# A change to a kernel

A Trainium2 kernel in Tile for eight cores. Each change is traced through the code before it is run; then its result is given, and at the end why.

## The inputs

From the reference program:

~~~python
kernel_name = 'mk_prb_d1_jaxref_r2_8f5806'
_drawn_inputs = setup_float32
def setup_float32(seed: int=0):
    np.random.seed(seed)
    _w = jnp.asarray
    def _L0_attn_setup():
        import jax, jax.numpy as jnp
        import numpy as np
        D_MODEL = 512
        N_HEADS = 64
        D_HEAD = D_MODEL // N_HEADS
        B = 2
        S = 1024
        def _xavier(key, fan):
            lim = np.sqrt(6.0 / (2 * fan)).astype(np.float32)
            return jax.random.uniform(key, (fan, fan), dtype=jnp.float32, minval=-lim, maxval=lim)
        key = jax.random.key(0)
        ks = jax.random.split(key, 9)
        blim = 1.0 / np.sqrt(D_MODEL)
        def bias(k):
            return jax.random.uniform(k, (D_MODEL,), dtype=jnp.float32, minval=-blim, maxval=blim)
        return {'x': jax.random.normal(ks[0], (B, S, D_MODEL), dtype=jnp.float32), 'Wq': _xavier(ks[1], D_MODEL), 'bq': bias(ks[2]), 'Wk': _xavier(ks[3], D_MODEL), 'bk': bias(ks[4]), 'Wv': _xavier(ks[5], D_MODEL), 'bv': bias(ks[6]), 'Wo': _xavier(ks[7], D_MODEL), 'bo': jnp.zeros((D_MODEL,), dtype=jnp.float32), 'beta': jnp.zeros((1,), dtype=jnp.float32)}
    _L0_attn_in = _L0_attn_setup()
    def _L0_ffn_setup():
        import jax, jax.numpy as jnp
        import numpy as np
        FP8_MAX = 448.0
        key = jax.random.key(0)
        k_x, k_w, k_b = jax.random.split(key, 3)
        B, S, IN, OUT = (4, 4096, 512, 512)
        x = jax.random.normal(k_x, (B, S, IN), dtype=jnp.float32)
        w_fp32 = jax.random.normal(k_w, (OUT, IN), dtype=jnp.float32)
        weight_fp8 = w_fp32.astype(jnp.float8_e4m3fn).astype(jnp.float32)
        bias = jax.random.normal(k_b, (OUT,), dtype=jnp.float32)
        input_scale = jnp.ones((1,), dtype=jnp.float32)
        weight_scale = jnp.ones((1,), dtype=jnp.float32)
        return {'x': x, 'weight_fp8': weight_fp8, 'bias': bias, 'input_scale': input_scale, 'weight_scale': weight_scale}
    _L0_ffn_in = _L0_ffn_setup()
    _d = {'L0_attn_x': _L0_attn_in['x'], 'L0_attn_Wq': _L0_attn_in['Wq'], 'L0_attn_bq': _L0_attn_in['bq'], 'L0_attn_Wk': _L0_attn_in['Wk'], 'L0_attn_bk': _L0_attn_in['bk'], 'L0_attn_Wv': _L0_attn_in['Wv'], 'L0_attn_bv': _L0_attn_in['bv'], 'L0_attn_Wo': _L0_attn_in['Wo'], 'L0_attn_bo': _L0_attn_in['bo'], 'L0_attn_beta': _L0_attn_in['beta'], 'L0_ffn_weight_fp8': _L0_ffn_in['weight_fp8'], 'L0_ffn_bias': _L0_ffn_in['bias'], 'L0_ffn_input_scale': _L0_ffn_in['input_scale'], 'L0_ffn_weight_scale': _L0_ffn_in['weight_scale']}
    _x0 = _d['L0_attn_x']
    _d['L0_attn_x'] = jax.random.normal(jax.random.fold_in(jax.random.key(0), 1), (4, 2048, 512), dtype=_x0.dtype)
    del _x0
    return _d
def setup_float32(seed=0):
    import zlib
    import numpy as np
    out = dict(_drawn_inputs(seed))
    spreads = {'L0_attn_bo': (0.0, 0.8)}
    factors = {'L0_attn_Wq': 8.0,
     'L0_attn_bq': 24.819,
     'L0_attn_Wk': 8.0,
     'L0_attn_bk': 27.858,
     'L0_attn_Wv': 8.0,
     'L0_attn_bv': 8.0,
     'L0_attn_Wo': 8.0}
    for name, (base, spread) in spreads.items():
        noise = np.random.default_rng([zlib.crc32(name.encode()), seed]).standard_normal(out[name].shape)
        drawn = base * np.exp(spread * noise) if base else spread * noise
        out[name] = jnp.asarray(drawn.astype(out[name].dtype))
    for name, factor in factors.items():
        out[name] = (out[name] * factor).astype(out[name].dtype)
    return out
def setup_inputs():
    return {k: jnp.asarray(v).astype(jnp.bfloat16) for k, v in setup_float32(0).items()}
~~~

## The kernel

This version passes the check below.

~~~python
import numpy as np
import concourse.bass as bass
from concourse import mybir
from concourse.libnrt import (
    PhysicalAddress,
    get_dma_mask_from_physical,
    logical_to_physical_core_id,
)
BF = mybir.dt.bfloat16
F32 = mybir.dt.float32
OP = mybir.AluOpType
AF = mybir.ActivationFunctionType
ET = mybir.EngineType
AX = mybir.AxisListType
U16 = mybir.dt.uint16
def input_shard_spec():
    return {"L0_attn_x": (("core_a", "core_b"), "hbm", None)}
def _consts():
    p = np.arange(128)
    t = np.zeros((128, 748), np.float32)
    head = (p[:, None] // 8) % 4
    t[:, 0:4] = head == np.arange(4)[None]
    t[:, 4:76] = (p[:, None] // 8) % 8 == (np.arange(72) // 9)[None]
    t[:, 76:108] = np.arange(32)[None] >= (p[:, None] % 32)
    t[:, 108:236] = np.eye(128)
    t[:, 236:748] = -1.0 * ((p[:, None] % 64) == (np.arange(512) // 8)[None])
    return t
def _peer(arm, rank):
    core = arm.logical - arm.logical % 8 + rank
    phys = logical_to_physical_core_id(core, arm.node_id_4)
    pa = PhysicalAddress.from_phys(phys, node_id=arm.node_id_4)
    return pa, get_dma_mask_from_physical(arm.pa.phys, pa.phys)
def _mask_between(arm, src, dst):
    base = arm.logical - arm.logical % 8
    s = logical_to_physical_core_id(base + src, arm.node_id_4)
    d = logical_to_physical_core_id(base + dst, arm.node_id_4)
    return get_dma_mask_from_physical(s, d)
def kernel(tc, ins, outs):
    from contextlib import ExitStack
    nc = tc.nc
    x = ins["L0_attn_x"]
    W = {n: ins["L0_attn_W" + n] for n in "qkvo"}
    W["f"] = ins["L0_ffn_weight_fp8"]
    out = outs[0]
    NB = 8
    V, A, G, PE = nc.vector, nc.scalar, nc.gpsimd, nc.tensor
    def bc(ap, shape):
        return ap.broadcast_to(shape)
    es = ExitStack()
    with es:
        P1 = es.enter_context(tc.tile_pool(name="p1", bufs=1))
        PW = es.enter_context(tc.tile_pool(name="pw", bufs=1, space=bass.MemoryType.PSUM))
        PS = es.enter_context(tc.tile_pool(name="ps", bufs=4, space=bass.MemoryType.PSUM))
        PO = es.enter_context(tc.tile_pool(name="po", bufs=3, space=bass.MemoryType.PSUM))
        ph1 = ExitStack()
        R1 = ph1.enter_context(tc.tile_pool(name="r1", bufs=1))
        R2 = ph1.enter_context(tc.tile_pool(name="r2", bufs=2))
        R3 = ph1.enter_context(tc.tile_pool(name="r3", bufs=3))
        x_sb = P1.tile([128, NB, 512], BF, name="x_sb")
        xr = x.rearrange("o (b p) d -> p (o b) d", p=128)
        WT = {n: (R1 if n == "o" else P1).tile([128, 4, 512], BF, name="wt_" + n) for n in "kqvfo"}
        wo = P1.tile([128, 4, 512], BF, name="wo")
        def load_x(pr):
            nc.sync.dma_start(x_sb[:, 2 * pr : 2 * pr + 2, :], xr[:, 2 * pr : 2 * pr + 2, :])
        def load_w(n):
            nc.sync.dma_start_transpose(WT[n][:], W[n][:, :])
        load_x(0)
        load_w("k")
        load_x(1)
        load_w("q")
        table = nc.inline_tensor(_consts(), name="ctab")
        cst = P1.tile([128, 748], BF, name="cst")
        G.dma_start(cst[:], table[:])
        mask4 = P1.tile([128, 4], F32, name="mask4")
        smask = cst[:, 4:76]
        causal = cst[:, 76:108]
        ident = cst[:, 108:236]
        headneg = cst[:, 236:748]
        scal = P1.tile([128, 4], BF, name="scal")
        for i, n in enumerate(("L0_attn_beta", "L0_ffn_input_scale", "L0_ffn_weight_scale")):
            nc.scalar.dma_start(scal[:, i : i + 1], ins[n][:].unsqueeze(0).broadcast_to([128, 1]))
        rows = R1.tile([1, 3, 512], BF, name="rows")
        for i, n in enumerate("kqv"):
            nc.scalar.dma_start(rows[:, i, :], ins["L0_attn_b" + n][:].unsqueeze(0))
        rbc = R1.tile([128, 2, 512], BF, name="rbc")
        for i, n in enumerate(("L0_attn_bo", "L0_ffn_bias")):
            nc.scalar.dma_start(rbc[:, i, :], ins[n][:].unsqueeze(0).broadcast_to([128, 512]))
        be = P1.tile([128, 1], F32, name="be")
        A.activation(be[:], scal[:, 0:1], AF.Exp)
        sw = P1.tile([128, 1], F32, name="sw")
        V.tensor_tensor(sw[:], scal[:, 1:2], scal[:, 2:3], OP.mult)
        rin = P1.tile([128, 1], F32, name="rin")
        V.reciprocal(rin[:], scal[:, 1:2])
        V.tensor_copy(mask4[:], cst[:, 0:4])
        ones = P1.tile([1, 128], BF, name="ones")
        V.memset(ones[:], 1.0)
        mhalf = P1.tile([128, 2], F32, name="mhalf")
        G.memset(mhalf[:], -0.5)
        mone = P1.tile([128, 64], F32, name="mone")
        G.memset(mone[:], -1.0)
        vbd = []
        for i in range(2):
            t = P1.tile([128, 2, 4, 4, 144], BF, name=f"vbd{i}")
            G.memset(t[:].bitcast(F32), 0.0)
            vbd.append(t)
        carry = P1.tile([128, 4, 72], BF, name="carry")
        G.memset(carry[:], 0.0)
        recv = P1.tile([128, 7, NB, 512], BF, name="recv")
        out_sb = x_sb
        mv = P1.tile([128, NB, 2], F32, name="mv")
        st6 = P1.tile([128, NB, 6], F32, name="st6")
        rstd = P1.tile([128, NB], F32, name="rstd")
        vep = P1.tile([128, NB], F32, name="vep")
        rsy = P1.tile([128, NB], F32, name="rsy")
        nmy = P1.tile([128, NB], F32, name="nmy")
        MAG = float(1.5 * 2 ** 14)
        xnT, xqT, qT, kT = {}, {}, {}, {}
        def norm(pr):
            bs = slice(2 * pr, 2 * pr + 2)
            xn = R2.tile([128, 2, 512], BF, name="xn")
            for b in (2 * pr, 2 * pr + 1):
                V.bn_stats(st6[:, b, :], x_sb[:, b, :])
                V.bn_aggr(mv[:, b, :], st6[:, b, :])
            V.tensor_scalar(vep[:, bs], mv[:, bs, 1], 1e-5, None, OP.add)
            G.tensor_tensor(rstd[:, bs], vep[:, bs], mhalf[:], OP.pow)
            for j, b in enumerate((2 * pr, 2 * pr + 1)):
                V.tensor_scalar(xn[:, j, :], x_sb[:, b, :], mv[:, b, 0:1], rstd[:, b : b + 1], OP.subtract, OP.mult)
            V.memset(xn[:, :, 0:1], 1.0)
            xnT[pr] = R2.tile([128, 2, 4, 128], BF, name="xnT")
            nc.sync.dma_start_transpose(xnT[pr][:].rearrange("p b k t -> p (b k) t"), xn[:].rearrange("p b d -> p (b d)"))
        def quant(pr):
            bs = slice(2 * pr, 2 * pr + 2)
            xq = R2.tile([128, 2, 512], BF, name="xq")
            y = R2.tile([128, 2, 512], F32, name="y")
            u = R2.tile([128, 2, 512], U16, name="u")
            V.tensor_scalar(rsy[:, bs], rstd[:, bs], rin[:], None, OP.mult)
            V.scalar_tensor_tensor(nmy[:, bs], mv[:, bs, 0], -1.0, rsy[:, bs], OP.mult, OP.mult)
            for j, b in enumerate((2 * pr, 2 * pr + 1)):
                A.activation(y[:, j, :], x_sb[:, b, :], AF.Identity, bias=nmy[:, b : b + 1], scale=rsy[:, b : b + 1])
            hi = y[:].rearrange("p b d -> p (b d)").bitcast(U16).rearrange("p (n two) -> p n two", two=2)[:, :, 1]
            V.tensor_scalar(u[:].rearrange("p b d -> p (b d)"), hi, 8.0, None, OP.add)
            V.tensor_scalar(xq[:].bitcast(U16), u[:], 0xFFF0, None, OP.bitwise_and)
            V.tensor_scalar(xq[:], xq[:], MAG, MAG, OP.add, OP.subtract)
            V.tensor_scalar(xq[:], xq[:], 448.0, -448.0, OP.min, OP.max)
            xqT[pr] = P1.tile([128, 2, 4, 128], BF, name=f"xqT{pr}")
            nc.sync.dma_start_transpose(xqT[pr][:].rearrange("p b k t -> p (b k) t"), xq[:].rearrange("p b d -> p (b d)"))
        def fold(i, n):
            ps = PS.tile([128, 512], F32, name="s")
            PE.matmul(ps[:], ones[:], WT[n][0:1, 0, :], start=True, stop=True)
            wb = R2.tile([128, 512], BF, name="wb")
            A.copy(wb[:], ps[:])
            V.tensor_tensor(WT[n][:], WT[n][:], bc(wb[:].unsqueeze(1), [128, 4, 512]), OP.subtract)
            G.tensor_copy(WT[n][0:1, 0, :], rows[:, i, :])
        def proj(pool, name, n, b):
            ps = pool.tile([128, 512], F32, name=name)
            for k in range(4):
                PE.matmul(ps[:], xnT[b // 2][:, b % 2, k, :], WT[n][:, k, :], start=(k == 0), stop=(k == 3), skip_group_check=True)
            return ps
        v_sb = P1.tile([128, NB, 4, 16, 9], BF, name="v_sb")
        srun = P1.tile([128, NB + 1, 4, 72], BF, name="srun")
        sloc = P1.tile([128, NB, 4, 3, 72], BF, name="sloc")
        G.memset(srun[:, 0, :, :], 0.0)
        run = PO.tile([128, 4, 72], F32, name="o")
        kx, qx = {}, {}
        def softmaxes(b):
            pr, j = b // 2, b % 2
            if j == 0:
                kx[pr] = R2.tile([128, 2, 512], BF, name="kx")
                qx[pr] = R2.tile([128, 2, 512], BF, name="qx")
            kps = proj(PS, "s", "k", b)
            qps = proj(PS, "s", "q", b)
            m = R3.tile([128, 128], BF, name="m")
            V.tensor_reduce(m[:, 0:64], kps[:].rearrange("p (h d) -> p h d", d=8), AX.X, OP.max)
            V.tensor_reduce(m[:, 64:128], qps[:].rearrange("p (h d) -> p h d", d=8), AX.X, OP.max)
            mps = PS.tile([128, 128], BF, name="s")
            PE.transpose(mps[:], m[:], ident)
            mT = R3.tile([128, 128], BF, name="mT")
            A.copy(mT[:], mps[:])
            PE.matmul(kps[:], mT[0:64, :], headneg[0:64, :], start=False, stop=True, skip_group_check=True)
            PE.matmul(qps[:], mT[64:128, :], headneg[64:128, :], start=False, stop=True, skip_group_check=True)
            A.activation(kx[pr][:, j, :], kps[:], AF.Exp, scale=be[:])
            A.activation(qx[pr][:, j, :], qps[:], AF.Exp, scale=be[:])
            k3 = kx[pr][:, j, :].rearrange("p (h d) -> p h d", d=8)
            z4 = R2.tile([128, 64, 4], F32, name="z4")
            z2 = R2.tile([128, 64, 2], F32, name="z2")
            z1 = R2.tile([128, 16, 4], F32, name="z1")
            G.tensor_tensor(z4[:], k3[:, :, 0:4], k3[:, :, 4:8], OP.add)
            G.tensor_tensor(z2[:], z4[:, :, 0:2], z4[:, :, 2:4], OP.add)
            G.tensor_tensor(z1[:].rearrange("p a h -> p (a h)"), z2[:, :, 0], z2[:, :, 1], OP.add)
            G.tensor_tensor(v_sb[:, b, :, :, 8], z1[:].rearrange("p a h -> p h a"), mone[:].rearrange("p (h a) -> p h a", a=16), OP.pow)
        def values(b):
            vps = PW.tile([128, 64, 8], F32, name="w")
            for k in range(4):
                PE.matmul(vps[:].rearrange("p (h a) d -> p h a d", h=4), xnT[b // 2][:, b % 2, k, :], WT["v"][:, k, :].rearrange("p (a h d) -> p h a d", h=4, d=8), start=(k == 0), stop=(k == 3))
            vv = v_sb[:, b, :, :, :].rearrange("p h a e -> p (h a) e")
            V.tensor_tensor(vv[:, :, 0:8], vps[:], bc(vv[:, :, 8:9], [128, 64, 8]), OP.mult)
        def states(b):
            pr, jb = b // 2, b % 2
            loc = [PO.tile([128, 2, 3, 72], F32, name="o") for _ in range(2)]
            for g in range(4):
                for j in range(4):
                    n = 32 * j + 32
                    for u in range(2):
                        a = 4 * g + 2 * u
                        rr = slice(64 * u, 64 * u + 64)
                        dst = loc[g // 2][rr, g % 2, j, :] if j < 3 else run[rr, g, :]
                        st = (j == 0 and g % 2 == 0) if j < 3 else (b == 0 and g == 0)
                        PE.matmul(dst.rearrange("p (i h e) -> p i h e", i=2, h=4), kx[pr][0:n, jb, 32 * a : 32 * a + 64], v_sb[0:n, b, :, a : a + 2, :].rearrange("p h i e -> p i h e"), start=st, stop=True, skip_group_check=True)
            for gp in range(2):
                V.tensor_tensor(sloc[:, b, 2 * gp : 2 * gp + 2, :, :].rearrange("p g j e -> p (g j) e"), loc[gp][:].rearrange("p g j e -> p (g j) e"), bc(smask.unsqueeze(1), [128, 6, 72]), OP.mult)
            V.tensor_tensor(srun[:, b + 1, :, :], run[:], bc(smask.unsqueeze(1), [128, 4, 72]), OP.mult)
        def flip(pr):
            for d, s, nm in ((kT, kx, "kT"), (qT, qx, "qT")):
                d[pr] = P1.tile([128, 2, 4, 128], BF, name=f"{nm}{pr}")
                nc.sync.dma_start_transpose(d[pr][:].rearrange("p b k t -> p (b k) t"), s[pr][:].rearrange("p b d -> p (b d)"))
        def fill(pr):
            t = vbd[pr % 2]
            for j in range(4):
                for h in range(4):
                    nc.sync.dma_start(
                        t[32 * h : 32 * h + 32, :, j, h, :],
                        v_sb[32 * j : 32 * j + 32, 2 * pr : 2 * pr + 2, h, :, :].rearrange("p b a e -> p b (a e)"),
                    )
        norm(0)
        fold(0, "k")
        fold(1, "q")
        load_w("v")
        load_x(2)
        load_x(3)
        norm(1)
        fold(2, "v")
        crow = P1.tile([128, 512], F32, name="crow")
        for pr in range(4):
            for b in (2 * pr, 2 * pr + 1):
                softmaxes(b)
            if pr == 0:
                load_w("f")
                load_w("o")
                V.tensor_scalar(WT["f"][:], WT["f"][:], sw[:], None, OP.mult)
                G.tensor_tensor(crow[:], rbc[:, 0, :], rbc[:, 1, :], OP.add)
            if pr + 2 < 4:
                norm(pr + 2)
            for b in (2 * pr, 2 * pr + 1):
                values(b)
                states(b)
            if pr == 1:
                for g in range(4):
                    for i in range(4):
                        q = 2 * (g % 2) + i % 2
                        nc.sync.dma_start(wo[32 * q : 32 * q + 32, 2 * (i // 2) + g // 2, :], WT["o"][32 * i : 32 * i + 32, g, :])
            flip(pr)
            quant(pr)
            if pr < 2:
                fill(pr)
            for b in (2 * pr, 2 * pr + 1):
                G.tensor_tensor(x_sb[:, b, :], x_sb[:, b, :], crow[:], OP.add)
        xc = x_sb
        cc = es.enter_context(tc.collective(replica_groups=[list(range(8))], shared_outs=[carry[:], recv[:]], sems=9))
        for arm in tc.SwitchCoreId([ET.Pool], n=128):
            r = arm.logical % 8
            if r % 2 == 0:
                pa, m = _peer(arm, r + 1)
                cc.remote_dma(carry[:], srun[:, NB, :, :], remote_sem=cc.sems[0], pid=pa.pnc, routing_id=pa.rid, dma_engine_mask=m)
            else:
                cc.wait_inc(cc.sems[0], bin(_mask_between(arm, r - 1, r)).count("1"), acquire=[carry[:]])
        ph1.close()
        Q2 = es.enter_context(tc.tile_pool(name="q2", bufs=2, reuse_waits="tile"))
        outf = out.rearrange("n (h b p) d -> n h p b d", p=128, b=NB)
        pts = {}
        def scores(b):
            pr, pj = b // 2, b % 2
            kbd = Q2.tile([128, 16, 4, 32], BF, name="kbd")
            for h in range(4):
                V.tensor_scalar(kbd[:, :, h, :], kT[pr][:, pj, :, :].rearrange("p g (j s) -> p (g j) s", s=32), mask4[:, h : h + 1], None, OP.mult)
            sc = [PS.tile([128, 16, 32], F32, name="s") for _ in range(4)]
            for g in range(4):
                for j in range(4):
                    for i in range(4):
                        rr = slice(32 * i, 32 * i + 32)
                        PE.matmul(sc[i][:, 4 * g + j, :], kbd[rr, 4 * g + j, :, :].rearrange("p h s -> p (h s)"), qT[pr][rr, pj, g, 32 * j : 32 * j + 32], start=True, stop=True)
            pts[b] = [Q2.tile([128, 16, 32], BF, name=f"pt{i}") for i in range(4)]
            cm = bc(causal.unsqueeze(1), [128, 16, 32])
            V.tensor_tensor(pts[b][0][:], sc[0][:], cm, OP.mult)
            for i in range(1, 4):
                A.copy(pts[b][i][:], sc[i][:])
                V.tensor_tensor(pts[b][i][:], pts[b][i][:], cm, OP.mult)
        def attend(b):
            pr, pj = b // 2, b % 2
            sb = Q2.tile([128, 4, 72], BF, name="sb")
            V.tensor_tensor(sb[:], srun[:, b, :, :], carry[:], OP.add)
            ob = [PO.tile([128, 4, 2, 36], F32, name="o") for _ in range(2)]
            for g in range(4):
                for u in range(2):
                    rr = slice(64 * u, 64 * u + 64)
                    PE.matmul(ob[u][:, g, :, :].rearrange("p i e -> p (i e)"), qT[pr][rr, pj, g, :], sb[rr, g, :], start=(g == 0), stop=False, skip_group_check=True)
            for g in range(4):
                for j in range(1, 4):
                    for u in range(2):
                        rr = slice(64 * u, 64 * u + 64)
                        cs = slice(32 * j, 32 * j + 32)
                        PE.matmul(ob[u][cs, g, :, :].rearrange("p i e -> p (i e)"), qT[pr][rr, pj, g, cs], sloc[rr, b, g, j - 1, :], start=False, stop=False, skip_group_check=True, tile_position=(64 * u, 32 * j))
            for i in range(4):
                for g in range(4):
                    a = 4 * g + i
                    for j in range(4):
                        PE.matmul(ob[i // 2][32 * j : 32 * j + 32, g, i % 2, :].rearrange("p (h e) -> p h e", e=9), pts[b][i][:, 4 * g + j, :], vbd[pr % 2][:, pj, j, :, 9 * a : 9 * a + 9], start=False, stop=True, skip_group_check=True)
            o_sb = Q2.tile([128, 4, 128], BF, name="o_sb")
            for u in range(2):
                rd = Q2.tile([128, 32], F32, name="rd")
                of = ob[u][:].rearrange("p g i (h e) -> p (g i h) e", e=9)
                V.reciprocal(rd[:], of[:, :, 8])
                V.tensor_tensor(o_sb[:, 2 * u : 2 * u + 2, :].rearrange("p k (q d) -> p (k q) d", d=8), of[:, :, 0:8], bc(rd[:].unsqueeze(2), [128, 32, 8]), OP.mult)
            return o_sb
        def finish(b, o_sb):
            pr, pj = b // 2, b % 2
            fo = PW.tile([128, 512], F32, name="w")
            for k in range(4):
                PE.matmul(fo[:], xqT[pr][:, pj, k, :], WT["f"][:, k, :], start=(k == 0), stop=False)
            tps = PO.tile([128, 4, 128], BF, name="o")
            for g in range(4):
                PE.transpose(tps[:, g, :], o_sb[:, g, :], ident)
            oT = Q2.tile([128, 4, 128], BF, name="oT")
            A.copy(oT[:], tps[:])
            for k in range(4):
                PE.matmul(fo[:], oT[:, k, :], wo[:, k, :], start=False, stop=(k == 3))
            V.tensor_tensor(out_sb[:, b, :], fo[:], xc[:, b, :], OP.add)
        def ship(b):
            for arm in tc.SwitchCoreId([ET.Pool, ET.SP], n=128):
                r = arm.logical % 8
                if r:
                    pa, m = _peer(arm, 0)
                    cc.remote_dma(recv[:, r - 1, b, :], out_sb[:, b, :], remote_sem=cc.sems[1 + b], pid=pa.pnc, routing_id=pa.rid, dma_engine_mask=m)
                else:
                    n = sum(bin(_mask_between(arm, s, 0)).count("1") for s in range(1, 8))
                    nc.sync.dma_start(outf[0, 0, :, b, :], out_sb[:, b, :])
                    cc.wait_inc(cc.sems[1 + b], n, acquire=[recv[:, :, b, :]])
                    for s in range(1, 8):
                        nc.sync.dma_start(outf[s // 2, s % 2, :, b, :], recv[:, s - 1, b, :])
        es.enter_context(tc.manual_schedule(engines={ET.PE}))
        scores(0)
        for b in range(NB):
            o_sb = attend(b)
            if b + 1 < NB:
                scores(b + 1)
            finish(b, o_sb)
            if b in (1, 3):
                fill(2 + b // 2)
            ship(b)
~~~

## The check

Each version is built for the chip and then run in the instruction-level simulator with its race detector on. The run must end, and the outputs must be finite and agree with the reference within bounds. A version can fail by a data race, a semaphore race, a deadlock, NaN or inf, wrong values, a read of memory that it has not written, or a refusal by the build. The simulator fills memory that was never written with NaN and refuses most reads of bytes that still belong to an earlier tile. Tile gives a tile its slot at its first write; tiles of one tag take their slots in the order in which the code first writes them, while other ready work may be reordered; a deadlock over slots is found when the kernel is built.

## Change 1, to the kernel above

~~~diff
--- before.py
+++ after.py
@@ -96,8 +96,6 @@
         V.memset(ones[:], 1.0)
         mhalf = P1.tile([128, 2], F32, name="mhalf")
         G.memset(mhalf[:], -0.5)
-        mone = P1.tile([128, 64], F32, name="mone")
-        G.memset(mone[:], -1.0)
         vbd = []
         for i in range(2):
             t = P1.tile([128, 2, 4, 4, 144], BF, name=f"vbd{i}")
@@ -187,7 +185,7 @@
             G.tensor_tensor(z4[:], k3[:, :, 0:4], k3[:, :, 4:8], OP.add)
             G.tensor_tensor(z2[:], z4[:, :, 0:2], z4[:, :, 2:4], OP.add)
             G.tensor_tensor(z1[:].rearrange("p a h -> p (a h)"), z2[:, :, 0], z2[:, :, 1], OP.add)
-            G.tensor_tensor(v_sb[:, b, :, :, 8], z1[:].rearrange("p a h -> p h a"), mone[:].rearrange("p (h a) -> p h a", a=16), OP.pow)
+            V.reciprocal(v_sb[:, b, :, :, 8], z1[:].rearrange("p a h -> p h a"))
         def values(b):
             vps = PW.tile([128, 64, 8], F32, name="w")
             for k in range(4):
~~~

### Trace

1. Hunk 1 removes the tile `mone` ([128, 64] F32, pool P1, 256 bytes per partition) and its `G.memset(mone[:], -1.0)`. Hunk 2 replaces the GpSimd `tensor_tensor` with `OP.pow` on `z1` and `mone` by `V.reciprocal(v_sb[:, b, :, :, 8], z1[:].rearrange("p a h -> p h a"))`. It touches `z1` (R2, bufs=2, tag z1), column 8 of `v_sb[:, b]`, and no PSUM bank, semaphore or pool size other than P1, which shrinks.

2. Are there other readers of `mone`? The only printed use was the `OP.pow` line, and that line is gone. `mhalf`, used by `norm`, is a separate tile and its memset stays. No name is left dangling.

3. Is the arithmetic the same? The old line computes z1 ** -1.0, and the new one 1/z1. `z1` is [128, 16, 4] F32. It is filled through `z1[:].rearrange("p a h -> p (a h)")`, so z1[p, a, h] is the sum of eight exponentials for head 4a+h. The rearranged input has shape [128, 4, 16] with strides 1 and 4 elements. The output `v_sb[:, b, :, :, 8]` has shape [128, 4, 16] as (h, a), with strides 144 and 9 elements. Both walk h then a, so element (h, a) receives 1/z1[a, h], exactly as before. The old `mone` was constant, so its own ordering carried nothing.

4. Are the operands legal? Input F32 in SBUF, output BF in SBUF, both starting at partition 0 over 128 partitions. The output starts at element b·576+8, byte offset 1152b+16, which is aligned to two bytes. The Vector engine computes in fp32 and converts on write. The kernel already has `V.reciprocal(rd[:], of[:, :, 8])` with a strided input, and its output there is F32; here the output is BF. Could a low-precision check refuse a bf16 reciprocal? Such a check concerns accumulation, and a reciprocal sums nothing along the free dimension; each element is written once. The instruction has a single SBUF tensor input, so the different-quadrant hazard of two inputs cannot arise.

5. Can z1 be zero or overflow? Each group of eight has its maximum subtracted through `headneg` before `AF.Exp`, with `be` = exp(beta) = 1 because beta is zero. The maximum is rounded to bf16 in `m`, so the top exponent is near 0 and may be off by a rounding of the maximum. The largest term stays well away from zero unless the maximum is enormous, and the old pow took the same z1. The reciprocal is finite wherever the pow was.

6. Now the new cross-engine order. Trip b=0: GpSimd writes `z4`, `z2`, `z1`; the Vector engine reads `z1`. These are Tile tiles, and Tile draws the read-after-write edge and its semaphore. `tc.manual_schedule(engines={ET.PE})` comes later, just before `scores(0)`, and names PE only, so it does not cover this stretch. Trip b=2 takes the z1 slot of b=0: its release depends on the Vector read, so the GpSimd write waits. Trip b=7 uses the slot of b=5 in the same way.

7. Can that wait form a cycle? In `softmaxes(b)` the Vector reciprocal waits on GpSimd z1, which waits on z4's read of `kx`, written by ScalarE `AF.Exp`, which waits on the PE matmul fed by `mT`, fed by the Vector `tensor_reduce` earlier in code order. Every edge points backward in code. The following `values(b)` on the Vector engine already waited for column 8 from GpSimd. Slots are first written in code order, so no tag gains an inverted order.

8. Readers of column 8: `values(b)` reads `vv[:, :, 8:9]` as `bc(vv[:, :, 8:9], [128, 64, 8])` and writes `vv[:, :, 0:8]`. Formerly this was a GpSimd to Vector dependency; now writer and reader are both on the Vector engine. The Trainium skill's Vector engine page warns that the pipeline flush does not make a same-engine read-after-write safe, so a semaphore is needed. Tile tracks the access to `v_sb` and supplies it. `states(b)` reads `v_sb[0:n, b, ...]` on PE and `fill` reads it by DMA; both dependencies are tracked through the same tile, and now carry a Vector tick.

9. Does accuracy shift? The Vector reciprocal is an iterative divide according to the Vector engine page; rounding to bf16 dominates. The normaliser also feeds both values and the denominator column, so a last-bit change cancels in part.

10. Space: P1 loses 256 bytes and nothing grows. Weighing all: no fault was found. The riskiest access is the bf16 write of `v_sb[:, b, :, :, 8]` by `V.reciprocal`; its order is closed by `vv[:, :, 0:8]` following on a tracked tile, and its shape by the matching "p h a" rearrangement. The forecast is a pass, with a small residue for a builder rule on a bf16 reciprocal.

Verdict before the run: it passes the check (chance of passing: 91 in 100).

### Result

The version was refused by the build.

~~~text
ValueError: Not accumulating in float32! This might be a precision bug. Fix or silence `with nc.allow_low_precision(reason=...):`
~~~

## Trying a fix

The message is a refusal at build time: an instruction that the builder wants in float32 does not have it. It prints no line, so the place is likely the one line that the change adds, `V.reciprocal(v_sb[:, b, :, :, 8], ...)`. `z1` is F32, but `v_sb` is BF, so this reciprocal has a BF output. Step 4 raised this rule and set it aside because nothing is summed; the builder evidently does not exempt a reciprocal. The other two reciprocals, into `rin` and `rd`, write F32 tiles and stood in the passing version. A repair can supply an F32 output for the reciprocal and leave the narrowing to a plain copy. Writing back into `z1` needs no further tile, and nothing else reads the old sums. Silencing the check would leave the fault.

~~~diff
--- before.py
+++ after.py
@@ -186,5 +186,6 @@
             G.tensor_tensor(z2[:], z4[:, :, 0:2], z4[:, :, 2:4], OP.add)
             G.tensor_tensor(z1[:].rearrange("p a h -> p (a h)"), z2[:, :, 0], z2[:, :, 1], OP.add)
-            V.reciprocal(v_sb[:, b, :, :, 8], z1[:].rearrange("p a h -> p h a"))
+            V.reciprocal(z1[:], z1[:])
+            V.tensor_copy(v_sb[:, b, :, :, 8], z1[:].rearrange("p a h -> p h a"))
         def values(b):
             vps = PW.tile([128, 64, 8], F32, name="w")
~~~

The reciprocal now reads and writes F32, and the copy rounds once to BF in the same (h, a) order. The input and output of the in-place reciprocal coincide element for element, as in the kernel's `xq` lines. Tile orders the reciprocal after the GpSimd sum, the copy after the reciprocal, and the slot's next write after the copy. Space stays 256 bytes per partition below the passing version. What remains is a small risk of a shifted schedule or rounding. Chance of passing: 93 in 100.

The patched version passed the check.

The run confirms that an F32 reciprocal followed by a copy to BF builds and meets the bounds; it was not run on a chip. The patch cures the fault at the build and keeps the move off `OP.pow`. It gives up the single instruction: each of the eight trips gains a Vector copy. The values are still rounded to BF once. One sentence of the try needs correcting: "Silencing the check would leave the fault." The message offers silencing as a second way, and the refusal is the only fault reported. The Trainium skill's page on the Vector engine says that the engine computes in fp32, so the refused line too would round once, at its write, and the patch makes that same rounding in the copy. The printed code shows no other reciprocal to mend.

## Why change 1 failed

The rule comes from the message together with the dtypes in the code: the builder wants a float32 result from this instruction. For this reciprocal it looks at the output's dtype and does not ask whether anything is summed. What protected the line before the change was the instruction itself: the GpSimd `OP.pow` wrote the same bf16 column and built, so the check did not object to that instruction with this output.

On a chip. The build refuses this version, so no program exists and nothing reaches a chip.

The trace in hindsight. Step 4 went wrong. It quoted `V.reciprocal(rd[:], of[:, :, 8])`, noted that "its output there is F32; here the output is BF", and asked the right question. It then closed the question with "Such a check concerns accumulation, and a reciprocal sums nothing along the free dimension". That is sound arithmetic but an unchecked statement about when the builder raises the message. Step 10 kept the cause only as "a small residue for a builder rule on a bf16 reciprocal".

The printed code gave the sign: the reciprocals that passed write F32, the new one writes a tile declared `BF`. The check's list of failures names a refusal by the build, but does not name this rule. The patched version keeps the step from F32 to BF that step 4 discussed, but makes it in `V.tensor_copy`.

Step 3 holds: strides 1 and 4 in, 144 and 9 out, give the same (h, a) pairing. Step 5's statement that `be` is 1 holds, since beta is zeros. Step 10's "no fault was found" is false for the same reason as step 4.

To carry over. When an operation is moved to `V.reciprocal`, compare the output tile's dtype with those of the reciprocals that already build. For a bf16 destination, the build refuses the line even though the instruction sums nothing. Either write the reciprocal to an F32 tile and narrow it with a copy, as the patch does, or, where the one rounding is intended, use the `nc.allow_low_precision` that the message names.
